# A change to a kernel

A Trainium2 kernel in Tile for eight cores. Each change is traced through the code before it is run; then its result is given, and at the end why.

## The inputs

From the reference program:

~~~python
kernel_name = 'mk_perceiver_d1_seqx_r4_216559'
~~~

The reference program's inputs, by name, type and shape, before any split over the cores:

~~~text
x: bfloat16 [1, 256, 512]
ctx_512: bfloat16 [1, 4096, 128]
L0_xattn_Wq: bfloat16 [2048, 512]
L0_xattn_w_kc_q: bfloat16 [16, 128, 384]
L0_xattn_w_kc_kv: bfloat16 [16, 128, 128]
L0_xattn_W_qr: bfloat16 [16, 384, 64]
L0_xattn_W_kr: bfloat16 [16, 128, 64]
L0_xattn_Wo: bfloat16 [512, 2048]
L0_attn_ln_w: bfloat16 [512]
L0_attn_ln_b: bfloat16 [512]
L0_attn_W_in: bfloat16 [512, 1536]
L0_attn_W_out: bfloat16 [512, 512]
L0_ffn_w1: bfloat16 [1408, 512]
L0_ffn_w2: bfloat16 [512, 1408]
L0_ffn_w3: bfloat16 [1408, 512]
~~~

## The kernel

This version passes the check below.

~~~python
from contextlib import ExitStack
import numpy as np
import ml_dtypes
from concourse import mybir
import concourse.bass as bass
from concourse.mybir import AluOpType as A, ActivationFunctionType as AF, AxisListType as AX, EngineType as ET
BF = mybir.dt.bfloat16
F32 = mybir.dt.float32
G8 = [list(range(8))]
ALLAX = ("core_a", "core_b", "hbm")
MAGIC = 12582912.0
EPS = 1e-5
SYNC = mybir.DependencyInfo(mybir.DependencyClass.Sync, mybir.DependencyReason.DATA)
def input_shard_spec():
    return {
        "ctx_512": (None, ALLAX, None),
        "L0_xattn_Wq": (ALLAX, None),
        "L0_xattn_w_kc_q": (ALLAX, None, None),
        "L0_xattn_w_kc_kv": (ALLAX, None, None),
        "L0_xattn_W_qr": (ALLAX, None, None),
        "L0_xattn_W_kr": (ALLAX, None, None),
        "L0_xattn_Wo": (None, ALLAX),
        "L0_ffn_w1": (ALLAX, None),
        "L0_ffn_w3": (ALLAX, None),
        "L0_ffn_w2": (None, ALLAX),
    }
def _tables():
    bf = ml_dtypes.bfloat16
    dim = 384
    inv = 1.0 / 10000.0 ** (np.arange(0, dim, 2, dtype=np.float64) / dim)
    inv = np.repeat(inv, 2)
    tok = np.array([2 * p + qt for qt in range(2) for p in range(128)], dtype=np.float64)
    ang = inv[:, None] * tok[None, :]
    cos, sin = np.cos(ang), np.sin(ang)
    sinp = np.concatenate([sin[192:], -sin[:192]], axis=0)
    qtab = np.stack([cos, sinp], axis=1).reshape(3, 128, 2, 256).transpose(1, 0, 2, 3)
    qtab = np.ascontiguousarray(qtab).reshape(128, 3 * 2 * 256).astype(bf)
    dim = 128
    inv = 1.0 / 10000.0 ** (np.arange(0, dim, 2, dtype=np.float64) / dim)
    inv = np.repeat(inv, 2)
    pos = np.arange(4096, dtype=np.float64)
    ang = pos[:, None] * inv[None, :]
    cos, sin = np.cos(ang), np.sin(ang)
    sins = np.concatenate([-sin[:, :64], sin[:, 64:]], axis=1)
    kvtab = np.stack([cos.reshape(8, 128, 4, 128), sins.reshape(8, 128, 4, 128)], axis=2)
    kvtab = np.ascontiguousarray(kvtab).reshape(8, 128, 1024).astype(bf)
    inv = 1.0 / 10000.0 ** (np.arange(0, 16, 2, dtype=np.float64) / 16)
    pos = np.arange(256, dtype=np.float64)
    ang = np.repeat(pos[:, None] * inv[None, :], 2, axis=1)
    C = np.ones((256, 2, 4, 32))
    C[..., :16] = np.cos(ang)[:, None, None, :]
    S = np.zeros((256, 2, 4, 16))
    sg = np.sin(ang) * np.tile([-1.0, 1.0], 8)[None, :]
    S[:] = sg[:, None, None, :]
    sc = 1.0 / np.sqrt(32.0)
    C[:, 0] *= sc
    S[:, 0] *= sc
    tab = np.concatenate([C.reshape(256, 256), S.reshape(256, 128)], axis=1)
    rtab = np.zeros((8, 128, 384), np.float32)
    for r in range(8):
        for g in range(4):
            rtab[r, 32 * g:32 * g + 32] = tab[32 * r:32 * r + 32]
    return qtab, kvtab, rtab.astype(np.float32)
def _consts():
    bf = ml_dtypes.bfloat16
    ident = np.eye(128, dtype=np.float32)
    sel = np.zeros((128, 2, 4, 32), np.float32)
    for r in range(8):
        for a in range(16):
            for qt in range(2):
                sel[16 * r + a, qt, :, 2 * a + qt] = 1.0
    i32 = np.tile(np.eye(32, dtype=np.float32), (4, 4))
    bones = np.kron(np.eye(4, dtype=np.float32), np.ones((32, 32), np.float32))
    return np.concatenate([ident, sel.reshape(128, 256), i32, bones], axis=1).astype(bf)
def kernel(tc, ins, outs):
    nc = tc.nc
    V, S, P, T = nc.vector, nc.scalar, nc.gpsimd, nc.tensor
    qtab_h, kvtab_h, rtab_h = _tables()
    cst_h = _consts()
    d_qtab = nc.inline_tensor(qtab_h, name="qtab")
    d_kvtab = nc.inline_tensor(kvtab_h, name="kvtab")
    d_rtab = nc.inline_tensor(rtab_h, name="rtab")
    d_cst = nc.inline_tensor(cst_h, name="cstb")
    x = ins["x"]
    ctx = ins["ctx_512"]
    Wq = ins["L0_xattn_Wq"]
    wkcq = ins["L0_xattn_w_kc_q"]
    wkckv = ins["L0_xattn_w_kc_kv"]
    Wqr = ins["L0_xattn_W_qr"]
    Wkr = ins["L0_xattn_W_kr"]
    Wo = ins["L0_xattn_Wo"]
    Win = ins["L0_attn_W_in"]
    Wout = ins["L0_attn_W_out"]
    lnw = ins["L0_attn_ln_w"]
    lnb = ins["L0_attn_ln_b"]
    w1, w2, w3 = ins["L0_ffn_w1"], ins["L0_ffn_w2"], ins["L0_ffn_w3"]
    out = outs[0]
    def mm(o, l, r, start=True, stop=True):
        return T.matmul(o, lhsT=l, rhs=r, start=start, stop=stop)
    with ExitStack() as stack, tc.sbuf_pool(name="sb", bufs=1) as sb, tc.sbuf_pool(name="wk", bufs=1) as wk, tc.manual_schedule():
        xt = sb.tile([128, 2, 512], BF, name="xt")
        kv = sb.tile([128, 4, 128], BF, name="kv")
        kvt = sb.tile([128, 2, 4, 128], BF, name="kvt")
        cst = sb.tile([128, 640], BF, name="cst")
        wqn = sb.tile([128, 2, 512], BF, name="wqn")
        wkr = sb.tile([128, 2, 64], BF, name="wkr")
        wkcq_t = sb.tile([128, 2, 384], BF, name="wkcq_t")
        qtab = sb.tile([128, 3, 2, 256], BF, name="qtab")
        wqr = sb.tile([128, 3, 2, 64], BF, name="wqr")
        wkv_t = sb.tile([128, 2, 128], BF, name="wkv_t")
        wo_t = sb.tile([128, 4, 256], BF, name="wo_t")
        xr4 = sb.tile([128, 512], BF, name="xr4")
        rtab = sb.tile([128, 384], F32, name="rtab")
        win = sb.tile([128, 4, 1536], BF, name="win")
        wout = sb.tile([128, 4, 512], BF, name="wout")
        lr = sb.tile([128, 2, 4], BF, name="lr")
        w1n = sb.tile([88, 2, 512], BF, name="w1n")
        w3n = sb.tile([88, 2, 512], BF, name="w3n")
        w2n = sb.tile([128, 4, 176], BF, name="w2n")
        late = {}
        nc.sync.dma_start(out=xt[:], in_=x[0].rearrange("(p i) d -> p i d", i=2))
        pid = nc.sync.partition_id()
        S.dma_start(out=kv[:], in_=ctx[0].rearrange("(p j) d -> p j d", j=4))
        S.dma_start(out=cst[:, 0:128], in_=d_cst[:, 0:128])
        nc.sync.dma_start(out=kvt[:].rearrange("p s j d -> p s (j d)"), in_=d_kvtab[bass.ds(pid, 1), :, :].rearrange("o p (s f) -> p (o s) f", s=2))
        nc.sync.dma_start(out=wqn[:], in_=Wq.rearrange("(h k) d -> k h d", h=2))
        nc.sync.dma_start(out=wkr[:], in_=Wkr.rearrange("h d r -> d h r"))
        for h in range(2):
            nc.sync.dma_start(out=wqr[:, :, h, :], in_=Wqr[h].rearrange("(c p) r -> p c r", p=128))
        nc.sync.dma_start(out=wkcq_t[:], in_=wkcq.rearrange("h k q -> k h q"))
        nc.sync.dma_start(out=qtab[:], in_=d_qtab[:, :].rearrange("p (c s f) -> p c s f", c=3, s=2))
        nc.sync.dma_start(out=w1n[:], in_=w1.rearrange("(i p) d -> p i d", p=88))
        nc.sync.dma_start(out=w3n[:], in_=w3.rearrange("(i p) d -> p i d", p=88))
        nc.sync.dma_start(out=w2n[:], in_=w2.rearrange("(j p) c -> p j c", p=128))
        ident = cst[:, 0:128]
        sel4 = cst[:, 128:384].rearrange("p (q c t) -> p q (c t)", q=2, c=4)
        i32x4 = cst[:, 384:512]
        bones = cst[:, 512:640]
        c512 = sb.tile([128, 1], BF, name="c512")
        V.memset(c512[:], 1.0 / 512.0)
        wmf = sb.tile([128, 2], F32, name="wmf")
        wmb = sb.tile([128, 2], BF, name="wmb")
        warm = sb.tile([128, 512], BF, name="warm")
        V.memset(warm[:], 0.0)
        onef = sb.tile([128, 128], F32, name="onef")
        V.memset(onef[:], 1.0)
        mhalf = sb.tile([128, 2], F32, name="mhalf")
        V.memset(mhalf[:], -0.5)
        magc = sb.tile([128, 1], F32, name="magc")
        V.memset(magc[:], MAGIC)
        wst = sb.tile([128, 4], F32, name="wst")
        V.memset(wst[:], 0.0)
        kvr = sb.tile([128, 4, 130], BF, name="kvr")
        V.memset(kvr[:, :, 128:130], 1.0)
        par = sb.tile([128, 2, 514], BF, name="par")
        V.memset(par[:, :, 513:514], 0.0)
        P4 = sb.tile([128, 128], F32, name="P4")
        kvTa = sb.tile([128, 256], BF, name="kvTa")
        kvTb = sb.tile([128, 256], BF, name="kvTb")
        KV = [sb.tile([128, 8, 260], BF, name=f"KV{i}") for i in range(2)]
        KT = [sb.tile([128, 8, 256], BF, name=f"KT{i}") for i in range(2)]
        xc = sb.tile([128, 2, 512], BF, name="xc")
        hT = sb.tile([128, 4, 2, 128], BF, name="hT")
        wqT = sb.tile([128, 4, 2, 128], BF, name="wqT")
        qkT = sb.tile([128, 2, 256], BF, name="qkT")
        wqrT = sb.tile([128, 576], BF, name="wqrT")
        wkrT = sb.tile([128, 128], BF, name="wkrT")
        Wt = sb.tile([128, 2, 2, 3, 128], BF, name="Wt")
        RS = sb.tile([128, 256], F32, name="RS")
        D2 = sb.tile([128, 2, 128], F32, name="D2")
        qT = sb.tile([128, 2, 256], BF, name="qT")
        M = sb.tile([128, 2, 512], BF, name="M")
        Mm = sb.tile([128, 2], BF, name="Mm")
        Q1 = sb.tile([128, 8, 4, 176], BF, name="Q1")
        Q3 = sb.tile([128, 8, 4, 176], BF, name="Q3")
        Q2 = sb.tile([128, 11, 512], BF, name="Q2")
        sn1 = sb.tile([128, 704], BF, name="sn1")
        sn3 = sb.tile([128, 704], BF, name="sn3")
        sA = sb.tile([128, 512], BF, name="sA")
        sB = sb.tile([48, 512], BF, name="sB")
        swb = sb.tile([128, 3], F32, name="swb")
        wp = sb.tile([128, 4, 1536], BF, name="wp")
        wop = sb.tile([128, 4, 512], BF, name="wop")
        wom = sb.tile([128, 4], BF, name="wom")
        bwr = sb.tile([128, 384], F32, name="bwr")
        lwT = sb.tile([128, 8], F32, name="lwT")
        brep = sb.tile([128, 4, 32], BF, name="brep")
        xcL = sb.tile([128, 128], F32, name="xcL")
        xcN = sb.tile([32, 512], BF, name="xcN")
        mux = sb.tile([128, 2], F32, name="mux")
        ctxN = sb.tile([128, 4, 128], BF, name="ctxN")
        ctxT = sb.tile([128, 4, 128], BF, name="ctxT")
        rden = sb.tile([128, 2, 2], F32, name="rden")
        recv = sb.tile([128, 2, 514], BF, name="recv")
        wsr = sb.tile([128, 8, 4], F32, name="wsr")
        KTR = sb.tile([128, 8, 128], BF, name="KTR")
        VR = sb.tile([128, 8, 128], BF, name="VR")
        fr = sb.tile([32, 8, 512], BF, name="fr")
        cc = stack.enter_context(tc.collective(
            replica_groups=G8, sems=13,
            shared_outs=[KT[0][:], KT[1][:], KV[0][:], KV[1][:], wsr[:], Q1[:], Q3[:], recv[:], KTR[:], VR[:], Q2[:], fr[:]]))
        incs = {}
        def send(k, dst, src, **kw):
            incs[k] = cc.remote_dma_broadcast_einops(dst, src, remote_sem=cc.sems[k], **kw)
        def wait(k, t):
            cc.wait_inc(cc.sems[k], incs[k], acquire=[t])
        px_ = stack.enter_context(tc.psum_pool(name="px", bufs=1))
        def X(shape, dt, nm):
            return px_.tile(shape, dt, name=nm, tag="X", bufs=2)
        def OA(shape, dt, nm):
            return px_.tile(shape, dt, name=nm, tag="OA", bufs=1)
        def OB(shape, dt, nm):
            return px_.tile(shape, dt, name=nm, tag="OB", bufs=1)
        def dummy(scr, n, cols=256):
            for _ in range(n):
                mm(scr[:, 0:cols], warm[:, 0:128], warm[:, 0:cols])
        with tc.psum_pool(name="ps", bufs=1) as ps:
            def SS(nm):
                return ps.tile([128, 2, 512], F32, name=nm, tag="S", bufs=2)
            def SB(nm):
                return ps.tile([128, 2, 1024], BF, name=nm, tag="S", bufs=2)
            scr = OA([128, 512], F32, "scr")
            dummy(scr, 8, 512)
            st = wk.tile([128, 6], F32, name="st")
            mv = wk.tile([128, 2], F32, name="mv")
            sx = wk.tile([128, 2], F32, name="sx")
            mu_1 = wk.tile([128, 1], F32, name="mu_1")
            jx = wk.tile([128, 512], BF, name="jx")
            vv = wk.tile([128, 2], F32, name="vv")
            rs = wk.tile([128, 2], F32, name="rs")
            S.copy(jx[:, 0:2], warm[:, 0:2])
            S.activation(jx[:], xt[:, 1, :], AF.Copy, accum_out=sx[:, 0:1])
            V.bn_stats(st[:], xt[:, 0, :])
            V.bn_aggr(mv[:], st[:])
            V.tensor_scalar(mu_1[:], sx[:, 0:1], 1.0 / 512.0, None, A.mult)
            V.tensor_scalar(xc[:, 0, :], xt[:, 0, :], mv[:, 0:1], None, A.subtract)
            V.tensor_scalar(xc[:, 1, :], xt[:, 1, :], mu_1[:], None, A.subtract)
            S.activation(jx[:], xc[:, 1, :], AF.Square, accum_out=sx[:, 1:2])
            kf = kvr[:, :, 0:128]
            t1 = wk.tile([128, 4, 128], BF, name="t1")
            t2 = wk.tile([128, 4, 128], BF, name="t2")
            V.tensor_tensor(t1[:], kv[:], kvt[:, 0], A.mult)
            V.tensor_tensor(t2[:, :, 0:64], kv[:, :, 64:128], kvt[:, 1, :, 0:64], A.mult)
            V.tensor_tensor(t2[:, :, 64:128], kv[:, :, 0:64], kvt[:, 1, :, 64:128], A.mult)
            ph = [SB("ph"), SB("ph")]
            for i in range(2):
                for c in range(4):
                    T.transpose(ph[i][:, 0, c * 128:(c + 1) * 128], xc[:, i, c * 128:(c + 1) * 128], ident)
            S.copy(hT[:, :, 0, :], ph[0][:, 0, 0:512].rearrange("p (c k) -> p c k", c=4))
            V.tensor_copy(hT[:, :, 1, :], ph[1][:, 0, 0:512].rearrange("p (c k) -> p c k", c=4))
            V.tensor_tensor(kf, t1[:], t2[:], A.add)
            V.tensor_scalar(vv[:, 0:1], mv[:, 1:2], EPS, None, A.add)
            V.tensor_scalar(vv[:, 1:2], sx[:, 1:2], 1.0 / 512.0, EPS, A.mult, A.add)
            P.tensor_tensor(rs[:], vv[:], mhalf[:], A.pow)
            for i in range(2):
                P.tensor_scalar(D2[:, i, :], ident, rs[:, i:i + 1], None, A.mult)
            pw = [OB([128, 512], BF, "pw0"), X([128, 512], BF, "pw1")]
            for h in range(2):
                for c in range(4):
                    T.transpose(pw[h][:, c * 128:(c + 1) * 128], wqn[:, h, c * 128:(c + 1) * 128], ident)
            S.copy(wqT[:, :, 0, :], pw[0][:].rearrange("p (c k) -> p c k", c=4))
            V.tensor_copy(wqT[:, :, 1, :], pw[1][:].rearrange("p (c k) -> p c k", c=4))
            ptr = X([128, 512], BF, "ptr")
            for j in range(4):
                T.transpose(ptr[:, j * 128:(j + 1) * 128], kvr[:, j, 0:128], ident)
            S.copy(kvTa[:], ptr[:, 0:256])
            S.copy(kvTb[:], ptr[:, 256:512])
            send(0, KT[0][:], kvTa[:], repeat="R p f -> S p R f")
            send(1, KV[0][:], kvr[:, 0:2, :].rearrange("p j d -> p (j d)"), repeat="R p f -> S p R f")
            send(2, KT[1][:], kvTb[:], repeat="R p f -> S p R f")
            send(3, KV[1][:], kvr[:, 2:4, :].rearrange("p j d -> p (j d)"), repeat="R p f -> S p R f")
            wait(0, KT[0][:])
            wait(1, KV[0][:])
            wait(2, KT[1][:])
            wait(3, KV[1][:])
            pr = X([128, 512], BF, "pr")
            for c in range(3):
                T.transpose(pr[:, c * 128:(c + 1) * 128], wqr[:, c].rearrange("p h r -> p (h r)"), ident)
            T.transpose(pr[:, 384:512], wkr[:].rearrange("p h r -> p (h r)"), ident)
            V.tensor_copy(wqrT[:, 0:384], pr[:, 0:384])
            V.tensor_copy(wqrT[:, 384:576], pr[:, 0:192])
            V.tensor_copy(wkrT[:], pr[:, 384:512])
            pq = [SS("pq0"), SS("pq1")]
            for h in range(2):
                for c in range(4):
                    mm(pq[h][:, 0, 0:256], wqT[:, c, h, :], hT[:, c, :, :], start=(c == 0), stop=(c == 3))
            V.tensor_copy(qkT[:, 0, :], pq[0][:, 0, 0:256])
            anchor = S.copy(qkT[:, 1, :], pq[1][:, 0, 0:256])
            def wtil(v, tiles):
                for c in range(3):
                    for h in range(2):
                        mm(tiles[h][:, c * 128:(c + 1) * 128], wqrT[64 * h:64 * h + 64, 192 * v + 128 * c:192 * v + 128 * c + 128], wkrT[64 * h:64 * h + 64, :])
            qcs = []
            def qbig(c):
                pb = SS("pb")
                for h in range(2):
                    mm(pb[:, 0, h * 256:(h + 1) * 256], wkcq_t[:, h, c * 128:(c + 1) * 128], qkT[:, h, :])
                qb = wk.tile([128, 2, 256], BF, name="qb", bufs=3)
                S.copy(qb[:].rearrange("p h q -> p (h q)"), pb[:, 0, :])
                qc = wk.tile([128, 2, 2, 256], BF, name="qc", bufs=3)
                for v in range(2):
                    eng = P if (c, v) == (0, 1) else V
                    eng.tensor_tensor(qc[:, v], qb[:], qtab[:, c, v:v + 1, :].broadcast_to([128, 2, 256]), A.mult)
                qcs.append(qc)
            pwt = [OB([128, 384], F32, "pwt0"), X([128, 384], F32, "pwt1")]
            wtil(0, pwt)
            for h in range(2):
                V.tensor_copy(Wt[:, h, 0].rearrange("p c d -> p (c d)"), pwt[h][:])
            dummy(scr, 1)
            qbig(0)
            prs = X([128, 256], F32, "prs")
            mm(prs[:], onef[:], D2[:].rearrange("p i f -> p (i f)"))
            qbig(1)
            S.copy(RS[:], prs[:])
            pwt = [OB([128, 384], F32, "pwt2"), X([128, 384], F32, "pwt3")]
            wtil(1, pwt)
            qbig(2)
            for h in range(2):
                S.copy(Wt[:, h, 1].rearrange("p c d -> p (c d)"), pwt[h][:])
            dummy(scr, 5)
            pqt = [X([128, 256], F32, "pqt0"), OB([128, 256], F32, "pqt1")]
            order = [(0, 0), (1, 0), (1, 1), (2, 0), (2, 1), (0, 1)]
            for c, v in order:
                for h in range(2):
                    mm(pqt[h][:], Wt[:, h, v, c, :], qcs[c][:, v, h, :], start=(c == 0 and v == 0), stop=(c == 0 and v == 1))
            for h in range(2):
                V.tensor_tensor(qT[:, h, :], pqt[h][:], RS[:], A.mult)
            def later(out_, in_):
                i = nc.sync.dma_start(out=out_, in_=in_)
                tc.add_manual_dep(i.ins, anchor.ins.name, SYNC, reason="after kv")
                return i
            for c in range(4):
                later(xr4[32 * c:32 * c + 32, :], x[0, bass.ds(pid * 32, 32), :])
            later(wo_t[:], Wo.rearrange("(j p) c -> p j c", p=128))
            later(wkv_t[:], wkckv.rearrange("h k d -> k h d"))
            later(wout[:], Wout.rearrange("(j p) f -> p j f", p=128))
            later(lr[:, 0, :], lnw.rearrange("(p b) -> p b", b=4))
            later(lr[:, 1, :], lnb.rearrange("(p b) -> p b", b=4))
            later(cst[:, 128:640], d_cst[:, 128:640])
            later(win[:], Win.rearrange("(p b) n -> p b n", b=4))
            later(rtab[:], d_rtab[bass.ds(pid, 1), :, :].rearrange("o p f -> (o p) f"))
            po = [OA([128, 2, 256], F32, "poA"), OB([128, 2, 256], F32, "poB")]
            def scores(g):
                t, r = g // 8, g % 8
                s_ = SS("s_")
                for l in range(2):
                    mm(s_[:, l, :], KT[t][:, r, l * 128:(l + 1) * 128], qT[:].rearrange("p h q -> p (h q)"))
                pp = wk.tile([128, 2, 512], BF, name="pp", bufs=4)
                S.activation(pp[:], s_[:], AF.Exp)
                return pp
            def av(g, pp):
                t, r = g // 8, g % 8
                for l in range(2):
                    for k in range(4):
                        mm(po[k // 2][:, k % 2, 0:129], pp[:, l, k * 128:(k + 1) * 128],
                           KV[t][:, r, l * 130:l * 130 + 129], start=(g == 0 and l == 0 and k % 2 == 0), stop=(g == 15 and l == 1 and k % 2 == 1))
            isw = wk.tile([128, 3], F32, name="isw")
            def wsum_a():
                V.tensor_reduce(wst[:, 2:3], w2n[:].rearrange("p j c -> p (j c)"), AX.X, A.add, apply_absolute_value=True)
                send(4, wsr[:], wst[:], repeat="R p f -> S p R f")
                wait(4, wsr[:])
            def wsum_b():
                wsum = late["ws"]
                pwx = X([128, 3], F32, "pwx")
                mm(pwx[:], onef[:], wsum[:])
                V.tensor_scalar(swb[:], pwx[:], 1.0 / (1408.0 * 512.0), EPS, A.mult, A.max)
                V.reciprocal(isw[:], swb[:])
            def M_m():
                pwm = X([128, 2], F32, "pwm")
                for h in range(2):
                    for j in range(4):
                        mm(pwm[:, h:h + 1], wo_t[:, j, h * 128:(h + 1) * 128], c512[:], start=(j == 0), stop=(j == 3))
                V.tensor_copy(wmf[:], pwm[:])
                V.tensor_copy(wmb[:], wmf[:])
            def M_a(h):
                pw_ = X([128, 512], BF, "pw_")
                for j in range(4):
                    T.transpose(pw_[:, j * 128:(j + 1) * 128], wo_t[:, j, h * 128:(h + 1) * 128], ident)
                woT = wk.tile([128, 512], BF, name="woT", bufs=2)
                V.tensor_scalar(woT[:], pw_[:], wmf[:, h:h + 1], None, A.subtract)
                late["woT", h] = woT
            def M_b(h):
                pm = X([128, 512], F32, "pm")
                mm(pm[:], wkv_t[:, h, :], late["woT", h][:])
                V.tensor_copy(M[:, h, :], pm[:])
            def M_c():
                pmm = X([128, 2], F32, "pmm")
                for h in range(2):
                    mm(pmm[:, h:h + 1], wkv_t[:, h, :], wmb[:, h:h + 1])
                V.tensor_copy(Mm[:], pmm[:])
            def quant(wn, k, np_):
                n = wn.shape[1] * wn.shape[2]
                wf = wn[:].rearrange("p i d -> p (i d)")
                qo = wk.tile([128, 1024], BF, name="qo", bufs=2)
                V.tensor_scalar(qo[0:np_, 0:n], wf, isw[0:np_, k:k + 1], 192.0, A.mult, A.add)
                V.tensor_scalar(qo[0:np_, 0:n], qo[0:np_, 0:n], 191.0, 193.0, A.max, A.min)
                late["qo", k] = qo
            def q13(k, sn, Qd, sem):
                qo = late["qo", k]
                px = X([128, 4, 176], BF, "px")
                for i in range(2):
                    for b in range(4):
                        T.transpose(px[:, b, 88 * i:88 * i + 88], qo[0:88, i * 512 + b:(i + 1) * 512:4], ident[0:88, 0:88])
                V.tensor_scalar(sn[:], px[:].rearrange("p c f -> p (c f)"), 192.0, None, A.subtract)
                send(sem, Qd[:].rearrange("p r b f -> p r (b f)"), sn[:], repeat="R p f -> S p R f")
            def w2t():
                qo = late["qo", 2]
                px = X([128, 512], BF, "pxa")
                px2 = X([48, 512], BF, "pxb")
                for j in range(4):
                    T.transpose(px[:, j * 128:(j + 1) * 128], qo[:, j * 176:j * 176 + 128], ident)
                for j in range(4):
                    T.transpose(px2[:, j * 128:(j + 1) * 128], qo[:, j * 176 + 128:j * 176 + 176], ident)
                V.tensor_scalar(sA[:], px[:], 192.0, None, A.subtract)
                V.tensor_scalar(sB[:], px2[:], 192.0, None, A.subtract)
            def rope(src, c0, dst, ns, rr=None, bias=None, o=None, V=V):
                o = c0 if o is None else o
                n = 128 * ns
                ka = wk.tile([128, 256], F32, name="ka", bufs=2)
                kb = wk.tile([128, 8, 8, 2], F32, name="kb", bufs=2)
                s0 = src[:, o:o + n]
                sv = s0.rearrange("p (s i w) -> p s i w", s=4 * ns, w=2)
                tv = rtab[:, 256 + c0 // 2:256 + c0 // 2 + n // 2].rearrange("p (s i w) -> p s i w", s=4 * ns, w=2)
                V.tensor_tensor(ka[:, 0:n], s0, rtab[:, c0:c0 + n], A.mult)
                V.tensor_tensor(kb[:, 0:4 * ns, :, 0], sv[:, :, 0:8, 1], tv[:, :, :, 0], A.mult)
                V.tensor_tensor(kb[:, 0:4 * ns, :, 1], sv[:, :, 0:8, 0], tv[:, :, :, 1], A.mult)
                kav = ka[:, 0:n].rearrange("p (s f) -> p s f", s=4 * ns)
                if rr is None:
                    dv = dst.rearrange("p (s f) -> p s f", s=4 * ns)
                    V.tensor_tensor(dv[:, :, 0:16], kav[:, :, 0:16], kb[:, 0:4 * ns].rearrange("p s i w -> p s (i w)"), A.add)
                    V.tensor_copy(dv[:, :, 16:32], kav[:, :, 16:32])
                else:
                    V.tensor_tensor(kav[:, :, 0:16], kav[:, :, 0:16], kb[:, 0:4 * ns].rearrange("p s i w -> p s (i w)"), A.add)
                    V.scalar_tensor_tensor(dst, ka[:, 0:n], rr, bias, A.mult, A.add)
            def win_a():
                V.tensor_copy(lwT[:].rearrange("p (s b) -> p s b", s=2), lr[:])
                V.tensor_copy(brep[:], lr[:, 1, :].unsqueeze(2).broadcast_to([128, 4, 32]))
            def win_b():
                pbw = X([128, 384], F32, "pbw")
                for b in range(4):
                    for g in range(4):
                        mm(pbw[32 * g:32 * g + 32, :].rearrange("p (s h f) -> p s h f", s=3, h=4), brep[:, b, :],
                           win[:, b, :].rearrange("p (s h g f) -> p s h g f", s=3, h=4, g=4)[:, :, :, g, :], start=(b == 0), stop=(b == 3))
                bws = wk.tile([128, 384], F32, name="bws")
                V.tensor_copy(bws[:], pbw[:])
                rope(bws, 0, bwr[:, 0:256], 2, V=P)
                P.tensor_copy(bwr[:, 256:384], bws[:, 256:384])
            def win_c(b):
                V.tensor_scalar(wp[:, b, :], win[:, b, :], lwT[:, b:b + 1], None, A.mult)
            def side_x():
                st2 = wk.tile([128, 6], F32, name="st2")
                V.bn_stats(st2[:], xr4[:])
                V.bn_aggr(mux[:], st2[:])
                for c in range(4):
                    sl = slice(32 * c, 32 * c + 32)
                    V.tensor_scalar(xcL[sl, :], xr4[sl, c * 128:(c + 1) * 128], mux[sl, 0:1], None, A.subtract)
                V.tensor_scalar(xcN[:], xr4[0:32, :], mux[0:32, 0:1], None, A.subtract)
            def side_wout():
                sm = wk.tile([128, 4], F32, name="sm_")
                jk = wk.tile([128, 1024], BF, name="qa", bufs=1)
                for b in range(4):
                    V.tensor_scalar(jk[:, (b % 2) * 512:(b % 2) * 512 + 512], wout[:, b, :], 0.0, 0.0, A.add, A.add, accum_out=sm[:, b:b + 1])
                nmw = wk.tile([128, 4], F32, name="nmw")
                V.tensor_scalar(nmw[:], sm[:], 1.0 / 512.0, None, A.mult)
                V.tensor_copy(wom[:], nmw[:])
                for b in range(4):
                    P.tensor_scalar(wop[:, b, :], wout[:, b, :], nmw[:, b:b + 1], None, A.subtract)
            def wsum_r():
                wsum = wk.tile([128, 3], F32, name="wsum")
                V.tensor_reduce(wsum[:], wsr[:, :, 0:3].rearrange("p r f -> p f r"), AX.X, A.add)
                late["ws"] = wsum
            sides = {0: [wsum_a], 2: [side_x, lambda: P.tensor_copy(P4[:], i32x4)], 3: [wsum_r, M_m, wsum_b],
                     4: [lambda: quant(w1n, 0, 88), lambda: M_a(0)], 5: [lambda: M_a(1), lambda: quant(w3n, 1, 88)],
                     6: [lambda: q13(0, sn1, Q1, 5), lambda: M_b(0)], 7: [lambda: M_b(1), side_wout], 8: [lambda: q13(1, sn3, Q3, 6), M_c],
                     9: [win_a] + [lambda b=b: win_c(b) for b in range(4)],
                     10: [lambda: quant(w2n, 2, 128)], 12: [win_b], 13: [w2t]}
            for k, wn in enumerate((w1n, w3n)):
                jw = wk.tile([128, 1024], BF, name="qo", bufs=2)
                S.activation(jw[0:88, :], wn[:].rearrange("p i d -> p (i d)"), AF.Abs, accum_out=wst[0:88, k:k + 1])
            pps = [scores(0), scores(1)]
            for g in range(16):
                if g + 2 < 16:
                    pps.append(scores(g + 2))
                av(g, pps[g])
                for f in sides.get(g, []):
                    f()
            for h in range(2):
                V.reciprocal(rden[:, h, :], po[h][:, :, 128])
            for qt in range(2):
                S.activation(ctxN[:, 2 * qt, :], po[0][:, qt, 0:128], AF.Copy, scale=rden[:, 0, qt:qt + 1])
                V.tensor_scalar(ctxN[:, 2 * qt + 1, :], po[1][:, qt, 0:128], rden[:, 1, qt:qt + 1], None, A.mult)
            pct = [X([128, 256], BF, "pct0"), X([128, 256], BF, "pct1")]
            for qt in range(2):
                for h in range(2):
                    T.transpose(pct[qt][:, h * 128:(h + 1) * 128], ctxN[:, 2 * qt + h, :], ident)
            V.tensor_copy(ctxT[:, 0:2, :].rearrange("p k d -> p (k d)"), pct[0][:])
            S.copy(ctxT[:, 2:4, :].rearrange("p k d -> p (k d)"), pct[1][:])
            pM = [SS("pM0"), SS("pM1")]
            pmn = X([128, 2], F32, "pmn")
            for qt in range(2):
                for h in range(2):
                    mm(pM[qt][:, 0, :], ctxT[:, 2 * qt + h, :], M[:, h, :], start=(h == 0), stop=(h == 1))
                for h in range(2):
                    mm(pmn[:, qt:qt + 1], ctxT[:, 2 * qt + h, :], Mm[:, h:h + 1], start=(h == 0), stop=(h == 1))
            V.tensor_copy(par[:, 0, 0:512], pM[0][:, 0, :])
            S.copy(par[:, 1, 0:512], pM[1][:, 0, :])
            V.tensor_copy(par[:, :, 512], pmn[:])
            send(7, recv[:], par[:], rearrange="R (S a) q f -> S (R a) q f")
            wait(7, recv[:])
            px_scr = OA([128, 512], F32, "pxs")
            dummy(px_scr, 10)
        with tc.psum_pool(name="pt", bufs=1, reuse_waits="tile") as pt:
            def B(tag, shape, dt, nm):
                return pt.tile(shape, dt, name=nm, tag=tag, bufs=1)
            def LT(nm):
                return X([128, 130], F32, nm)
            scr = B("D", [128, 512], F32, "scr2")
            L1 = LT("L1")
            R1 = OA([128, 512], F32, "R1")
            for qt in range(2):
                mm(L1[:, 128:129], sel4[:, qt, :], recv[:, qt, 512:513], start=(qt == 0), stop=(qt == 1))
            for c in range(4):
                for qt in range(2):
                    mm(L1[32 * c:32 * c + 32, 0:128], sel4[:, qt, 0:32], recv[:, qt, c * 128:(c + 1) * 128], start=(qt == 0), stop=(qt == 1))
            for qt in range(2):
                mm(R1[:], sel4[:, qt, :], recv[:, qt, 0:512], start=(qt == 0), stop=False)
            mm(R1[:], i32x4[0:32, :], xcN[:], start=False, stop=True)
            Yb = wk.tile([128, 128], BF, name="Yb")
            V.tensor_tensor(Yb[:].rearrange("p (b f) -> p f b", b=4), L1[:, 0:128].rearrange("p (f b) -> p f b", b=4), xcL[:].rearrange("p (f b) -> p f b", b=4), A.add)
            YT = wk.tile([128, 4, 32], BF, name="YT")
            V.transpose(YT[:].rearrange("p b t -> p (b t)"), Yb[:])
            L1s = wk.tile([128, 130], F32, name="L1s")
            jq = wk.tile([128, 512], BF, name="jq")
            ss1 = wk.tile([128, 1], F32, name="ss1")
            S.activation(jq[:], R1[:], AF.Square, accum_out=ss1[:])
            S.copy(L1s[:, 0:129], L1[:, 0:129])
            v2 = wk.tile([128, 2], F32, name="v2")
            rr = sb.tile([128, 2], F32, name="rr")
            V.tensor_scalar(v2[:, 0:1], ss1[:], (1.0 + EPS) / 512.0, EPS * EPS, A.mult, A.add)
            P.tensor_tensor(rr[:, 0:1], v2[:, 0:1], mhalf[:, 0:1], A.pow)
            pK = OB([128, 128], F32, "pK")
            pVQ = B("A", [128, 2, 128], F32, "pVQ")
            for s, dst in ((1, pK[:]), (2, pVQ[:, 1, :]), (0, pVQ[:, 0, :])):
                for b in range(4):
                    for g in range(4):
                        mm(dst[32 * g:32 * g + 32, :].rearrange("p (h f) -> p h f", h=4), YT[:, b, :],
                           wp[:, b, s * 512:(s + 1) * 512].rearrange("p (h g f) -> p h g f", h=4, g=4)[:, :, g, :], start=(b == 0), stop=(b == 3))
            kf2 = wk.tile([128, 128], BF, name="kf2")
            rope(pK, 128, kf2[:], 1, rr[:, 0:1], bwr[:, 128:256], 0)
            KTs = sb.tile([128, 128], BF, name="KTs")
            V.transpose(KTs[:], kf2[:])
            Vs = sb.tile([128, 128], BF, name="Vs")
            Vf = wk.tile([128, 128], F32, name="Vf")
            S.activation(Vf[:], pVQ[:, 1, :], AF.Copy, scale=rr[:, 0:1])
            send(8, KTR[:], KTs[:], repeat="R p f -> S p R f")
            P.tensor_tensor(Vs[:], Vf[:], bwr[:, 256:384], A.add)
            send(9, VR[:], Vs[:], repeat="R (u a) f -> S (R a) u f", sizes={"a": 16})
            qf = wk.tile([128, 128], BF, name="qf")
            rope(pVQ[:, 0, :], 0, qf[:], 1, rr[:, 0:1], bwr[:, 0:128], 0)
            qTs = wk.tile([128, 128], BF, name="qTs")
            V.transpose(qTs[:], qf[:])
            send(10, Q2[:, 0:8, :], sA[:], repeat="R (u a) f -> S (R a) u f", sizes={"a": 16})
            send(11, Q2[:, 8:11, :], sB[:], repeat="R (u a) f -> S (R a) u f", sizes={"a": 16})
            wait(8, KTR[:])
            wait(9, VR[:])
            wait(5, Q1[:])
            wait(6, Q3[:])
            wait(10, Q2[:, 0:8, :])
            wait(11, Q2[:, 8:11, :])
            xrc = sb.tile([128, 128], F32, name="xrc")
            xrh = sb.tile([128, 128], BF, name="xrh")
            xrl = sb.tile([128, 128], BF, name="xrl")
            rx1 = wk.tile([128, 1], F32, name="rx1")
            x1c = wk.tile([128, 128], F32, name="x1c")
            mu1 = wk.tile([128, 1], F32, name="mu1")
            P.tensor_tensor(x1c[:], L1s[:, 0:128], xcL[:], A.add)
            P.tensor_tensor(mu1[:], L1s[:, 128:129], mux[:, 0:1], A.add)
            V.tensor_scalar(v2[:, 1:2], ss1[:], 1.0 / 512.0, EPS, A.mult, A.add)
            P.tensor_tensor(rr[:, 1:2], v2[:, 1:2], mhalf[:, 0:1], A.pow)
            P.tensor_scalar(rx1[:], rr[:, 1:2], 1.0, None, A.add)
            P.tensor_scalar(xrc[:], x1c[:], rx1[:], None, A.mult)
            P.tensor_copy(xrh[:], xrc[:])
            P.tensor_tensor(xrl[:], xrc[:], xrh[:], A.subtract)
            dummy(scr, 10)
            nm = wk.tile([128, 4], F32, name="nm")
            den = wk.tile([128, 4], F32, name="den")
            Pn = wk.tile([128, 4, 256], BF, name="Pn")
            pS = [B("B", [128, 256], F32, "pS0"), B("C", [128, 256], F32, "pS1"), OB([128, 256], F32, "pS2"), OA([128, 256], F32, "pS3")]
            for hh in range(4):
                for g in range(4):
                    sl = slice(32 * g, 32 * g + 32)
                    mm(pS[hh][sl, :].rearrange("p (r t) -> p r t", r=8), qTs[sl, 32 * hh:32 * hh + 32], KTR[sl, :, 32 * hh:32 * hh + 32])
            for hh in range(4):
                V.tensor_reduce(nm[:, hh:hh + 1], pS[hh][:], AX.X, A.max, negate=True)
                S.activation(Pn[:, hh, :].rearrange("p (i r a) -> p r i a", i=2, r=8), pS[hh][:].rearrange("p (r i a) -> p r i a", r=8, i=2), AF.Exp, bias=nm[:, hh:hh + 1], accum_out=den[:, hh:hh + 1])
            R2 = [B("A", [128, 256], F32, "R2a"), B("D", [128, 256], F32, "R2b")]
            def r2_init(lh):
                for c in range(4):
                    for ch in range(4):
                        mm(R2[c // 2][32 * ch:32 * ch + 32, (c % 2) * 128:(c % 2) * 128 + 128], ident[:, 32 * c:32 * c + 32], (xrh, xrl)[lh][:],
                           start=(c % 2 == 0 and lh == 0), stop=False)
            PTs = wk.tile([128, 4, 2, 128], BF, name="PTs")
            rd = wk.tile([128, 4], F32, name="rd")
            Dq = wk.tile([128, 4, 32], BF, name="Dq")
            RDs = wk.tile([128, 128], F32, name="RDs")
            pP = [X([128, 2, 2, 128], BF, "pP0"), B("B", [128, 2, 2, 128], BF, "pP1")]
            scr = OB([128, 512], F32, "scr5")
            dummy(scr, 3)
            for hh in range(4):
                for i in range(2):
                    T.transpose(pP[hh % 2][:, hh // 2, i, :], Pn[:, hh, i * 128:(i + 1) * 128], ident)
                dummy(scr, 1)
                if hh == 3:
                    V.reciprocal(rd[:], den[:])
                    V.tensor_tensor(Dq[:], i32x4[:, 0:32].unsqueeze(1).broadcast_to([128, 4, 32]), rd[:].unsqueeze(2).broadcast_to([128, 4, 32]), A.mult)
                V.tensor_copy(PTs[:, hh], pP[hh % 2][:, hh // 2])
            pC = B("C", [128, 128], F32, "pC")
            pRD = LT("pRD")
            mm(pRD[:, 0:128], bones, Dq[:].rearrange("p h q -> p (h q)"))
            V.tensor_copy(RDs[:], pRD[:, 0:128])
            r2_init(0)
            for hh in range(4):
                for i in range(2):
                    for g in range(4):
                        mm(pC[32 * g:32 * g + 32, 32 * hh:32 * hh + 32], VR[:, 2 * g + i, 32 * hh:32 * hh + 32], PTs[:, hh, i, 32 * g:32 * g + 32], start=(i == 0), stop=(i == 1))
            r2_init(1)
            c2T = wk.tile([128, 4, 32], BF, name="c2T")
            V.tensor_tensor(c2T[:].rearrange("p h q -> p (h q)"), pC[:], RDs[:], A.mult)
            L2 = LT("L2")
            for hh in range(4):
                for c in range(4):
                    mm(L2[32 * c:32 * c + 32, 128:129], c2T[:, hh, :], wom[:, hh:hh + 1], start=(hh == 0), stop=(hh == 3))
            for hh in range(4):
                for c in range(4):
                    mm(L2[32 * c:32 * c + 32, 0:128], c2T[:, hh, :], wop[:, hh, c * 128:(c + 1) * 128], start=(hh == 0), stop=(hh == 3))
            for w in range(2):
                for hh in range(4):
                    for c in range(4):
                        mm(R2[w][32 * c:32 * c + 32, :], c2T[:, hh, :], wop[:, hh, w * 256:(w + 1) * 256], start=False, stop=(hh == 3))
            x2c = wk.tile([128, 128], F32, name="x2c")
            V.tensor_tensor(x2c[:], L2[:, 0:128], xrc[:], A.add)
            amx = wk.tile([128, 2], F32, name="amx")
            ss2 = wk.tile([128, 2], F32, name="ss2")
            jq2 = wk.tile([128, 512], BF, name="jq2")
            V.tensor_reduce(amx[:, 0:1], R2[0][:], AX.X, A.max, apply_absolute_value=True)
            S.activation(jq2[:, 0:256], R2[0][:], AF.Square, accum_out=ss2[:, 0:1])
            V.tensor_reduce(amx[:, 1:2], R2[1][:], AX.X, A.max, apply_absolute_value=True)
            S.activation(jq2[:, 256:512], R2[1][:], AF.Square, accum_out=ss2[:, 1:2])
            am_ = wk.tile([128, 1], F32, name="am_")
            V.tensor_scalar(am_[:], amx[:, 0:1], amx[:, 1:2], EPS * EPS ** 0.5, A.max, A.max)
            rc = wk.tile([128, 1], F32, name="rc")
            V.reciprocal(rc[:], am_[:])
            tq = wk.tile([128, 128], F32, name="tq")
            V.tensor_scalar(tq[:], x2c[:], rc[:], 127.0, A.mult, A.mult)
            vs2 = wk.tile([128, 1], F32, name="vs2")
            V.tensor_scalar(vs2[:], ss2[:, 0:1], ss2[:, 1:2], 1.0 / 512.0, A.add, A.mult)
            xq = wk.tile([128, 128], BF, name="xq")
            V.tensor_scalar(xq[:].rearrange("p (b f) -> p f b", b=4), tq[:].rearrange("p (f b) -> p f b", b=4), MAGIC, MAGIC, A.add, A.subtract)
            vs3 = wk.tile([128, 1], F32, name="vs3")
            V.tensor_scalar(vs3[:], vs2[:], EPS, None, A.add)
            rs2 = wk.tile([128, 1], F32, name="rs2")
            P.tensor_tensor(rs2[:], vs3[:], mhalf[:, 0:1], A.pow)
            xqT = wk.tile([128, 4, 32], BF, name="xqT")
            V.transpose(xqT[:].rearrange("p b t -> p (b t)"), xq[:])
            scr = OA([128, 512], F32, "scr3")
            dummy(scr, 6)
            pB = OB([128, 352], F32, "pB")
            pA = [OA([128, 192], F32, "pA0"), B("B", [128, 160], F32, "pA1")]
            UU = ((0, 6), (6, 11))
            for pz, Qz, u0, u1 in ((pB, Q3, 0, 11), (pA[0], Q1, 0, 6), (pA[1], Q1, 6, 11)):
                for b in range(4):
                    for g in range(4):
                        mm(pz[32 * g:32 * g + 32, :].rearrange("p (u s a) -> p u s a", u=u1 - u0, s=2), xqT[:, b, :],
                           Qz[:, 2 * g:2 * g + 2, b, 16 * u0:16 * u1].rearrange("p s (u a) -> p u s a", a=16), start=(b == 0), stop=(b == 3))
            am1 = wk.tile([128, 1], F32, name="am1")
            V.tensor_scalar(am1[:], am_[:], rs2[:], EPS, A.mult, A.max)
            hsa = wk.tile([128, 1], F32, name="hsa")
            V.tensor_scalar(hsa[:], swb[:, 0:1], am1[:], 0.5 / 127.0, A.mult, A.mult)
            sb_ = wk.tile([128, 1], F32, name="sb_")
            V.tensor_scalar(sb_[:], swb[:, 1:2], am1[:], 1.0 / 127.0, A.mult, A.mult)
            mu2 = wk.tile([128, 1], F32, name="mu2")
            V.tensor_tensor(mu2[:], mu1[:], L2[:, 128:129], A.add)
            kk = wk.tile([128, 1], F32, name="kk")
            V.tensor_tensor(kk[:], hsa[:], sb_[:], A.mult)
            ik = wk.tile([128, 1], F32, name="ik")
            V.reciprocal(ik[:], kk[:])
            ek = wk.tile([128, 1], F32, name="ek")
            P.tensor_scalar(ek[:], ik[:], EPS / 127.0, None, A.mult)
            kw = wk.tile([128, 1], F32, name="kw")
            P.tensor_tensor(kw[:], kk[:], swb[:, 2:3], A.mult)
            x2f = wk.tile([128, 128], F32, name="x2f")
            P.tensor_scalar(x2f[:], x2c[:], mu2[:], None, A.add)
            pBs = wk.tile([128, 352], F32, name="pBs")
            S.copy(pBs[:], pB[:])
            th = wk.tile([128, 352], F32, name="th")
            ab = wk.tile([128, 352], F32, name="ab")
            ub = wk.tile([128, 352], F32, name="ub")
            ah = wk.tile([128, 2], F32, name="ah")
            SL = [slice(32 * u0, 32 * u1) for u0, u1 in UU]
            for w in range(2):
                S.activation(th[:, SL[w]], pA[w][:], AF.Tanh, scale=hsa[:])
            for w in range(2):
                V.tensor_tensor(ab[:, SL[w]], pA[w][:], pBs[:, SL[w]], A.mult)
            for w in range(2):
                V.scalar_tensor_tensor(ub[:, SL[w]], th[:, SL[w]], 1.0, ab[:, SL[w]], A.add, A.mult)
            for w in range(2):
                V.tensor_reduce(ah[:, w:w + 1], ub[:, SL[w]], AX.X, A.max, apply_absolute_value=True)
            ah4 = wk.tile([128, 2, 4], F32, name="ah4")
            V.tensor_tensor(ah4[:], ah[:].unsqueeze(2).broadcast_to([128, 2, 4]),
                            bones.rearrange("p (g t) -> p g t", g=4)[:, :, 0].unsqueeze(1).broadcast_to([128, 2, 4]), A.mult)
            pmx = B("C", [128, 8], F32, "pmx")
            scr = B("D", [128, 512], F32, "scr4")
            dummy(scr, 9)
            mm(pmx[:], P4[:], ah4[:].rearrange("p w g -> p (w g)"))
            j8 = wk.tile([128, 8], F32, name="j8")
            km = wk.tile([128, 1], F32, name="km")
            V.tensor_scalar(j8[:], pmx[:], 1.0 / 127.0, ek[:], A.mult, A.max, accum_out=km[:])
            s2 = wk.tile([128, 1], F32, name="s2")
            V.reciprocal(s2[:], km[:])
            hqT = wk.tile([128, 11, 32], BF, name="hqT")
            sh = wk.tile([128, 1], F32, name="sh")
            P.tensor_tensor(sh[:], km[:], kw[:], A.mult)
            pO = LT("pO")
            dummy(scr, 5)
            tq2 = th
            hq = wk.tile([128, 352], BF, name="hq")
            V.tensor_scalar(tq2[:, 0:192], ub[:, 0:192], s2[:], MAGIC, A.mult, A.add)
            S.activation(tq2[:, 192:352], ub[:, 192:352], AF.Identity, bias=magc[:], scale=s2[:])
            for u0, u1 in UU:
                sl = slice(32 * u0, 32 * u1)
                V.tensor_scalar(hq[:, sl], tq2[:, sl], MAGIC, None, A.subtract)
                V.transpose(hqT[:, u0:u1, :].rearrange("p u t -> p (u t)"), hq[:, sl])
                for u in range(u0, u1):
                    for c in range(4):
                        mm(pO[32 * c:32 * c + 32, 0:128], hqT[:, u, :], Q2[:, u, c * 128:(c + 1) * 128], start=(u == 0), stop=(u == 10))
            fo = sb.tile([128, 128], BF, name="fo")
            V.scalar_tensor_tensor(fo[:], pO[:, 0:128], sh[:], x2f[:], A.mult, A.add)
            send(12, fr[:].rearrange("t r (c f) -> t r c f", c=4), fo[:], repeat="R (c t) f -> S t R c f", sizes={"c": 4})
            wait(12, fr[:])
            nc.sync.dma_start(out=out[0].rearrange("(r t) f -> t r f", r=8), in_=fr[:])
~~~

## The check

Each version is built for the chip and then run in the instruction-level simulator with its race detector on. The run must end, and the outputs must be finite and agree with the reference within bounds. A version can fail by a data race, a semaphore race, a deadlock, NaN or inf, wrong values, a read of memory that it has not written, or a refusal by the build. The simulator fills memory that was never written with NaN and refuses most reads of bytes that still belong to an earlier tile. Tile gives a tile its slot at its first write; tiles of one tag take their slots in the order in which the code first writes them, while other ready work may be reordered; a deadlock over slots is found when the kernel is built. The race detector takes semaphore waits and drains, with what follows from them, as order. Queue order serves between TensorE's matmuls and transposes, except in the row-tile case below; on another engine it does not order a compute instruction's write after an earlier compute instruction's read, whatever the distance. It also counts as data races, when nothing orders them, two engines on one PSUM bank and 32-partition quadrant, reads included; two matmuls from different row tiles of one tiling mode into one bank and quadrant; and two Pool instructions in which different Q7 cores both read or both write the same 16 partitions, the cores being counted from each operand's start partition. A wait on an engine's compute instruction covers its earlier compute instructions. Most reads of SBUF or PSUM bytes last written under another tensor's name are refused, padding included.

## Change 1, to the kernel above

~~~diff
--- before.py
+++ after.py
@@ -163,12 +163,10 @@
         hT = sb.tile([128, 4, 2, 128], BF, name="hT")
         wqT = sb.tile([128, 4, 2, 128], BF, name="wqT")
         qkT = sb.tile([128, 2, 256], BF, name="qkT")
-        wqrT = sb.tile([128, 576], BF, name="wqrT")
-        wkrT = sb.tile([128, 128], BF, name="wkrT")
-        Wt = sb.tile([128, 2, 2, 3, 128], BF, name="Wt")
+        W2 = sb.tile([128, 3, 2, 64], BF, name="W2")
         RS = sb.tile([128, 256], F32, name="RS")
         D2 = sb.tile([128, 2, 128], F32, name="D2")
-        qT = sb.tile([128, 2, 256], BF, name="qT")
+        qr = sb.tile([128, 256], BF, name="qr")
         M = sb.tile([128, 2, 512], BF, name="M")
         Mm = sb.tile([128, 2], BF, name="Mm")
         Q1 = sb.tile([128, 8, 4, 176], BF, name="Q1")
@@ -273,23 +271,16 @@
             wait(1, KV[0][:])
             wait(2, KT[1][:])
             wait(3, KV[1][:])
-            pr = X([128, 512], BF, "pr")
-            for c in range(3):
-                T.transpose(pr[:, c * 128:(c + 1) * 128], wqr[:, c].rearrange("p h r -> p (h r)"), ident)
-            T.transpose(pr[:, 384:512], wkr[:].rearrange("p h r -> p (h r)"), ident)
-            V.tensor_copy(wqrT[:, 0:384], pr[:, 0:384])
-            V.tensor_copy(wqrT[:, 384:576], pr[:, 0:192])
-            V.tensor_copy(wkrT[:], pr[:, 384:512])
+            P.tensor_copy(W2[0:64, 0:2], wqr[64:128, 1:3])
+            P.tensor_copy(W2[0:64, 2], wqr[64:128, 0])
+            P.tensor_copy(W2[64:128, 0], wqr[0:64, 2])
+            P.tensor_copy(W2[64:128, 1:3], wqr[0:64, 0:2])
             pq = [SS("pq0"), SS("pq1")]
             for h in range(2):
                 for c in range(4):
                     mm(pq[h][:, 0, 0:256], wqT[:, c, h, :], hT[:, c, :, :], start=(c == 0), stop=(c == 3))
             V.tensor_copy(qkT[:, 0, :], pq[0][:, 0, 0:256])
             anchor = S.copy(qkT[:, 1, :], pq[1][:, 0, 0:256])
-            def wtil(v, tiles):
-                for c in range(3):
-                    for h in range(2):
-                        mm(tiles[h][:, c * 128:(c + 1) * 128], wqrT[64 * h:64 * h + 64, 192 * v + 128 * c:192 * v + 128 * c + 128], wkrT[64 * h:64 * h + 64, :])
             qcs = []
             def qbig(c):
                 pb = SS("pb")
@@ -302,29 +293,31 @@
                     eng = P if (c, v) == (0, 1) else V
                     eng.tensor_tensor(qc[:, v], qb[:], qtab[:, c, v:v + 1, :].broadcast_to([128, 2, 256]), A.mult)
                 qcs.append(qc)
-            pwt = [OB([128, 384], F32, "pwt0"), X([128, 384], F32, "pwt1")]
-            wtil(0, pwt)
-            for h in range(2):
-                V.tensor_copy(Wt[:, h, 0].rearrange("p c d -> p (c d)"), pwt[h][:])
             dummy(scr, 1)
             qbig(0)
+            qbig(1)
+            qbig(2)
             prs = X([128, 256], F32, "prs")
             mm(prs[:], onef[:], D2[:].rearrange("p i f -> p (i f)"))
-            qbig(1)
             S.copy(RS[:], prs[:])
-            pwt = [OB([128, 384], F32, "pwt2"), X([128, 384], F32, "pwt3")]
-            wtil(1, pwt)
-            qbig(2)
-            for h in range(2):
-                S.copy(Wt[:, h, 1].rearrange("p c d -> p (c d)"), pwt[h][:])
-            dummy(scr, 5)
-            pqt = [X([128, 256], F32, "pqt0"), OB([128, 256], F32, "pqt1")]
-            order = [(0, 0), (1, 0), (1, 1), (2, 0), (2, 1), (0, 1)]
+            dummy(scr, 4)
+            krs = {}
+            def kr(j):
+                pk = X([128, 512], F32, "pk")
+                mm(pk[:].rearrange("p (r k) -> p r k", r=2), wkr[:].rearrange("p h r -> p (h r)"), KT[j // 4][:, 2 * (j % 4):2 * (j % 4) + 2, :])
+                krt = wk.tile([128, 512], BF, name="krt", bufs=4)
+                if j % 2:
+                    V.tensor_copy(krt[:], pk[:])
+                else:
+                    S.copy(krt[:], pk[:])
+                krs[j] = krt
+            kr(0)
+            pqr = OB([128, 256], F32, "pqr")
+            order = [(0, 0), (1, 0), (1, 1), (2, 0), (0, 1), (2, 1)]
             for c, v in order:
                 for h in range(2):
-                    mm(pqt[h][:], Wt[:, h, v, c, :], qcs[c][:, v, h, :], start=(c == 0 and v == 0), stop=(c == 0 and v == 1))
-            for h in range(2):
-                V.tensor_tensor(qT[:, h, :], pqt[h][:], RS[:], A.mult)
+                    mm(pqr[64 * h:64 * h + 64, :], (wqr, W2)[v][:, c, h, :], qcs[c][:, v, h, :], start=(c == 0 and v == 0), stop=(c == 2 and v == 1))
+            V.tensor_tensor(qr[:], pqr[:], RS[:], A.mult)
             def later(out_, in_):
                 i = nc.sync.dma_start(out=out_, in_=in_)
                 tc.add_manual_dep(i.ins, anchor.ins.name, SYNC, reason="after kv")
@@ -344,7 +337,9 @@
                 t, r = g // 8, g % 8
                 s_ = SS("s_")
                 for l in range(2):
-                    mm(s_[:, l, :], KT[t][:, r, l * 128:(l + 1) * 128], qT[:].rearrange("p h q -> p (h q)"))
+                    for h in range(2):
+                        o = (g % 2) * 256 + l * 128
+                        mm(s_[:, l, h * 256:(h + 1) * 256], krs[g // 2][64 * h:64 * h + 64, o:o + 128], qr[64 * h:64 * h + 64, :])
                 pp = wk.tile([128, 2, 512], BF, name="pp", bufs=4)
                 S.activation(pp[:], s_[:], AF.Exp)
                 return pp
@@ -473,14 +468,17 @@
                      4: [lambda: quant(w1n, 0, 88), lambda: M_a(0)], 5: [lambda: M_a(1), lambda: quant(w3n, 1, 88)],
                      6: [lambda: q13(0, sn1, Q1, 5), lambda: M_b(0)], 7: [lambda: M_b(1), side_wout], 8: [lambda: q13(1, sn3, Q3, 6), M_c],
                      9: [win_a] + [lambda b=b: win_c(b) for b in range(4)],
-                     10: [lambda: quant(w2n, 2, 128)], 12: [win_b], 13: [w2t]}
+                     10: [lambda: quant(w2n, 2, 128)]}
             for k, wn in enumerate((w1n, w3n)):
                 jw = wk.tile([128, 1024], BF, name="qo", bufs=2)
                 S.activation(jw[0:88, :], wn[:].rearrange("p i d -> p (i d)"), AF.Abs, accum_out=wst[0:88, k:k + 1])
             pps = [scores(0), scores(1)]
+            kr(1)
             for g in range(16):
                 if g + 2 < 16:
                     pps.append(scores(g + 2))
+                if g % 2 == 0 and g // 2 + 2 < 8:
+                    kr(g // 2 + 2)
                 av(g, pps[g])
                 for f in sides.get(g, []):
                     f()
@@ -507,8 +505,10 @@
             V.tensor_copy(par[:, :, 512], pmn[:])
             send(7, recv[:], par[:], rearrange="R (S a) q f -> S (R a) q f")
             wait(7, recv[:])
+            win_b()
+            w2t()
             px_scr = OA([128, 512], F32, "pxs")
-            dummy(px_scr, 10)
+            dummy(px_scr, 2)
         with tc.psum_pool(name="pt", bufs=1, reuse_waits="tile") as pt:
             def B(tag, shape, dt, nm):
                 return pt.tile(shape, dt, name=nm, tag=tag, bufs=1)
@@ -604,7 +604,7 @@
             Dq = wk.tile([128, 4, 32], BF, name="Dq")
             RDs = wk.tile([128, 128], F32, name="RDs")
             pP = [X([128, 2, 2, 128], BF, "pP0"), B("B", [128, 2, 2, 128], BF, "pP1")]
-            scr = OB([128, 512], F32, "scr5")
+            scr = R2[1]
             dummy(scr, 3)
             for hh in range(4):
                 for i in range(2):
@@ -676,6 +676,10 @@
             V.tensor_scalar(am1[:], am_[:], rs2[:], EPS, A.mult, A.max)
             hsa = wk.tile([128, 1], F32, name="hsa")
             V.tensor_scalar(hsa[:], swb[:, 0:1], am1[:], 0.5 / 127.0, A.mult, A.mult)
+            x2f = wk.tile([128, 128], F32, name="x2f")
+            pBs = wk.tile([128, 352], F32, name="pBs")
+            V.tensor_copy(pBs[:, 0:192], pB[:, 0:192])
+            V.tensor_copy(pBs[:, 192:352], pB[:, 192:352])
             sb_ = wk.tile([128, 1], F32, name="sb_")
             V.tensor_scalar(sb_[:], swb[:, 1:2], am1[:], 1.0 / 127.0, A.mult, A.mult)
             mu2 = wk.tile([128, 1], F32, name="mu2")
@@ -688,10 +692,7 @@
             P.tensor_scalar(ek[:], ik[:], EPS / 127.0, None, A.mult)
             kw = wk.tile([128, 1], F32, name="kw")
             P.tensor_tensor(kw[:], kk[:], swb[:, 2:3], A.mult)
-            x2f = wk.tile([128, 128], F32, name="x2f")
             P.tensor_scalar(x2f[:], x2c[:], mu2[:], None, A.add)
-            pBs = wk.tile([128, 352], F32, name="pBs")
-            S.copy(pBs[:], pB[:])
             th = wk.tile([128, 352], F32, name="th")
             ab = wk.tile([128, 352], F32, name="ab")
             ub = wk.tile([128, 352], F32, name="ub")
~~~

### Trace

1. Hunks, in order.
- Tiles: `wqrT`, `wkrT`, `Wt`, `qT` go; `W2` [128,3,2,64] BF and `qr` [128,256] BF come.
- The four `pr` transposes go; four `P.tensor_copy` fill `W2` from `wqr` with a 64-partition shift.
- `wtil` and the `pwt` tiles (tags OB, X) go. `kr(j)` comes: PSUM tag X, SBUF tag `krt` with 4 slots. `pqr` (OB) replaces `pqt`.
- `scores` now does four matmuls of K=64 per call from `krs` and `qr`, into `s_` (tag S).
- `win_b` and `w2t` leave `sides` and run after `wait(7, recv[:])`; `kr(1)` to `kr(7)` are placed around the loop; `dummy(px_scr, 10)` becomes 2.
- `scr = R2[1]` replaces an OB tile.
- `x2f` and `pBs` are declared earlier; the `pBs` copy becomes two VectorE copies.

2. Does `W2` hold the right rows? The sine table is `[sin[192:], -sin[:192]]`, so row d of table half v=1 needs weight row (d+192) mod 384, with d = 128c+p. For p<64 this is chunk c+1 at partition p+64: c=0→1, 1→2, 2→0, matching `W2[0:64, 0:2]` from `wqr[64:128, 1:3]` and `W2[0:64, 2]` from chunk 0. For p≥64 it is chunk c+2 at partition p−64: c=0→2, 1→0, 2→1, matching the other two copies. All 128 partitions × 3 chunks × 2 heads are written before the first read.

3. Pool legality: the copies touch SBUF only, with shapes [64,2,2,64] and [64,2,64]. They write disjoint bytes of `W2`, and `wqr` is only read. How the shifted source maps to Q7 cores beside full-width Pool reads such as `ident` is not settled by the printed lines; these touch different tensors, and no verdict is rested on it.

4. `pqr`: `mm(pqr[64 * h:64 * h + 64, :], (wqr, W2)[v][:, c, h, :], qcs[c][:, v, h, :], ...)`. K=128, M=64, N=256. The first order entry is (0,0), which starts; the last is (2,1), which stops; six matmuls per head. Both heads sit in one bank but in quadrants 0–1 and 2–3. The Trainium skill's PSUM page has `first_mm` clear only the quadrants written, so the heads do not clear each other. Both use all 128 rows, so no row tile differs. `RS` is replicated over partitions by `onef`, so scaling 128 rows of `pqr` by it is right.

5. `kr(j)`: lhsT is `wkr` as [128, 128] (h r), rhs is `KT[j // 4]` for ranks 2(j%4) and 2(j%4)+1, N=512, exactly one fp32 bank. `scores(g)` reads `krs[g // 2]` at `(g % 2) * 256 + l * 128`. For g=0: j=0, columns 0 and 128, rank 0. For g=9: j=4, t=1, ranks 0–1, offset 256, rank 1 = 9%8. For g=15: j=7, ranks 6–7, rank 7. The mapping agrees.

6. Can the `krt` slots deadlock? `kr(0)` precedes `scores(0)` and `scores(1)`; `kr(1)` follows. At g=0, `scores(2)` reads `krs[1]`, then `kr(2)`. At g=4, `scores(6)` reads `krs[3]` and `kr(4)` takes slot 0, whose readers `scores(0)` and `scores(1)` were issued long before. At g=10, `kr(7)` reuses the slot of `kr(3)`, last read by `scores(7)` at g=5. Every reader is ahead of the reuse, so no cycle arises. Tag X rotates over two slots with each `pk` copied out at once.

7. `scores` in detail. `s_` is [128, 2, 512] F32: 4 KiB per partition, two banks, with l choosing the bank. For g=0, l=0 the two issued matmuls are:
h=0: lhsT `krs[0][0:64, 0:128]`, rhs `qr[0:64, :]`, output `s_[:, 0, 0:256]`.
h=1: lhsT `krs[0][64:128, 0:128]`, rhs `qr[64:128, :]`, output `s_[:, 0, 256:512]`.
K=64 starting at partition 0 is row tile 0; starting at 64 it is row tile 64. Both are of one tiling mode (64 rows by 128 columns). Outputs are bytes 0–1023 and 1024–2047 of the same 2 KiB bank, on all four quadrants.

8. Does anything order those two? They are consecutive on TensorE with no semaphore between them; the only readers, `S.activation(pp[:], s_[:], AF.Exp)`, come after all four. Is queue order enough? Not across row tiles: the Trainium skill's PSUM page states that different row tiles may not access one bank at the same time and that software must synchronise them; TensorE writes of that kind into one bank and quadrant were measured to raise the collision error. Disjoint columns do not help, since the rule is by bank and quadrant. The check names this pattern as a data race. The removed `wtil` also had K=64 row tiles, but wrote `tiles[h]`, with h=0 in an OB bank and h=1 in an X bank. That separation is lost here.

9. Could automatic dependency tracking insert a wait? Tile keeps TensorE-to-TensorE pairs in queue order only, and excepts row tiles from its bank safety, asking for separate PSUM tiles. Here both heads share `s_`. The next pair, l=1, repeats the conflict in the second bank.

10. Remaining places. The late `pS` matmuls use four row tiles, but each g also writes its own quadrant `sl`, so they stay apart. `win_b` after `wait(7, ...)` uses K=128 with column tiles and X, still inside the `ps` pool; its `bwr` is read only in the later `rope` calls, and `sA`/`sB` are written before sends 10 and 11.

11. `scr = R2[1]`: the dummies write columns 0:256 of tag D, all K=128. `r2_init(0)` then writes c=2 with start on each quadrant, which clears the dummy sums' bits. `dummy(scr, 1)` runs only inside the transpose loop, before `r2_init(0)`, so R2 is not spoiled. The two `pBs` copies cover columns 0–352 before `ab` reads them, and one engine reads `pB` there.

12. Weighing: arithmetic, slots and lifetimes close. The one fault met is in `scores`, from its first call and on every schedule: two K=64 row tiles into one bank and quadrant with no wait between them. The build has no printed reason to refuse it, and values would probably be right in program order. The forecast is that the race detector stops it as a PSUM data race.

Verdict before the run: it fails with a data race (chance of passing: 4 in 100).

### Result

The version failed with a data race.

~~~text
concourse.bass_interp.WorkerRaceCondition: Worker process crashed during simulation: 1 (exit code 1), 2 (exit code 1), 3 (exit code 1), 4 (exit code 1), 5 (exit code 1), 8 (exit code 1)
Worker 1 raised bass_rust.PsumBankConflict: PSUM bank conflict (core 0): PE WRITE(s__364) and the earlier PE WRITE(s__364) both use PSUM bank 4, partitions 0-31, and nothing orders them: the earlier instruction is PE instruction #123 and engine PE is only synchronized with PE instructions through #121. PSUM collision: two Tensor Engine matmuls from different row tiles (stationary operands at SBUF partitions 0 and 64, tiling mode 64x128) write the same PSUM bank quadrant (partitions 0-127 and 0-127) without ordering. The PE array runs different row tiles of one tiling mode concurrently; on trn2 [cut]
Prior Instruction I-365 :  PE Matmult wait:S[DVE_88]>=28 out=[dt.float32@s__364_set:[[1024, 128], [1, 256]]] in=[dt.bfloat16@qr_168_set:[[256, 64], [1, 256]], dt.bfloat16@krt_329_set:[[512, 64], [1, 128]]] start_tensor_calc=True stop_tensor_calc=True tile_size=(64, 128) tile_position=(0, 0) ldweights=False  layer=timed_kernel
Current Instruction I-366 :  PE Matmult out=[dt.float32@s__364_set+256:[[1024, 128], [1, 256]]] in=[dt.bfloat16@qr_168_set+16384:[[256, 64], [1, 256]], dt.bfloat16@krt_329_set+32768:[[512, 64], [1, 128]]] start_tensor_calc=True stop_tensor_calc=True tile_size=(64, 128) tile_position=(64, 0) ldweights=False  layer=timed_kernel
Prior Instruction Traceback:
File "kernel.py", line 475, in kernel
pps = [scores(0), scores(1)]
File "kernel.py", line 342, in scores
mm(s_[:, l, h * 256:(h + 1) * 256], krs[g // 2][64 * h:64 * h + 64, o:o + 128], qr[64 * h:64 * h + 64, :])
File "kernel.py", line 99, in mm
return T.matmul(o, lhsT=l, rhs=r, start=start, stop=stop)
E
~~~

## Trying a fix

Steps 7 to 9 found this fault: I-365 and I-366 are the h=0 and h=1 matmuls of `scores(0)`, row tiles 0 and 64, both in bank 4. Each head needs its own bank of `s_`, so h must choose the bank, and `av` must follow that layout.

~~~diff
--- before.py
+++ after.py
@@ -340,5 +340,5 @@
                     for h in range(2):
                         o = (g % 2) * 256 + l * 128
-                        mm(s_[:, l, h * 256:(h + 1) * 256], krs[g // 2][64 * h:64 * h + 64, o:o + 128], qr[64 * h:64 * h + 64, :])
+                        mm(s_[:, h, l * 256:(l + 1) * 256], krs[g // 2][64 * h:64 * h + 64, o:o + 128], qr[64 * h:64 * h + 64, :])
                 pp = wk.tile([128, 2, 512], BF, name="pp", bufs=4)
                 S.activation(pp[:], s_[:], AF.Exp)
@@ -348,5 +348,5 @@
                 for l in range(2):
                     for k in range(4):
-                        mm(po[k // 2][:, k % 2, 0:129], pp[:, l, k * 128:(k + 1) * 128],
+                        mm(po[k // 2][:, k % 2, 0:129], pp[:, k // 2, l * 256 + (k % 2) * 128:l * 256 + (k % 2) * 128 + 128],
                            KV[t][:, r, l * 130:l * 130 + 129], start=(g == 0 and l == 0 and k % 2 == 0), stop=(g == 15 and l == 1 and k % 2 == 1))
             isw = wk.tile([128, 3], F32, name="isw")
~~~

Row tile 0 now writes only the first bank of `s_` and row tile 64 only the second; reuse of the slot still waits for the Exp. In `av`, k // 2 selects the head and k % 2 the query half, so every product is kept. No space or slot changes. The remaining risks are later code that has not yet run, such as `scr = R2[1]`, the shifted Pool copies beside full-width Pool work, and bf16 rounding of `krt`; none looks decisive. Chance of passing: 77 in 100.

The patched version passed the check.

The run confirms the bank split together with the matching `av` index; neither hunk was tested alone, and the patched version was not run on a chip. The patch cures the fault: each bank of `s_` now takes one row tile. It adds no wait, keeps all of the change and leaves row tiles 0 and 64 free to overlap.

## Why change 1 failed

The rule is that queue order serves between TensorE writes except across row tiles of one tiling mode, which need different banks, different quadrants, or a wait or an explicit drain. It comes from the check and the Trainium skill's PSUM page. Before the change `scores` used K=128, one row tile for each bank of `s_`, and `wtil` gave each head its own bank.

A chip would be harmed too: by that page such writes raise error 1004 from 4 fp32 columns per matmul, and these have 256.

The trace in hindsight. The trace's forecast was right, by the right cause; steps 7 and 8 decided it. Recounted: `s_` is 4 KiB per partition, two banks; `pqr` has six matmuls per head; rank mapping 0, 1 and 7 for g=0, 9 and 15 holds; `krt` reuse at g=4 and g=10 holds; the `W2` chunks are right. Step 10 is false in one detail: `bwr` is read not only in the `rope` calls but also by `P.tensor_tensor(Vs[:], Vf[:], bwr[:, 256:384], A.add)`; that read also comes after `win_b`, so its conclusion stands. Step 3 is false in calling the Pool core mapping unsettled: the check counts cores from each operand's start partition, so cores 0–3 read `wqr[64:128]`. That the tensors differ does not settle it either, since the check's rule goes by partitions. Whether a race follows was left open there; the patched version passed with those copies, which closes it for the checker, not for a chip. Step 12's "values would probably be right" is a guess about the unpatched version, whose values no run showed.

To carry over. When a change splits a K=128 matmul into K=64 halves at partitions 0 and 64, check that the two halves write different PSUM banks or quadrants, or that a wait or an explicit drain orders them; disjoint columns of one bank do not separate row tiles.
